# A change to a kernel

A Trainium2 kernel in raw Bass. Each change is traced through the code before it is run; then its result is given, and at the end why.

## The inputs

From the reference program:

~~~python
kernel_name = 'mk_xattn_ffn_d2_seqx_r4_9ff374'
~~~

The reference program's inputs, by name, type and shape:

~~~text
x: float32 [2, 512, 1024]
ctx_4096: float32 [2, 1024, 1024]
mask_BxSxS2_ff0: float32 [2, 512, 1024]
L0_xattn_x1_scale: float32 [1]
L0_xattn_x1_zp: float32 [1]
L0_xattn_x2_scale: float32 [1]
L0_xattn_x2_zp: float32 [1]
L0_ffn_W: float32 [1024, 1024]
L0_ffn_b: float32 [1024]
L0_ffn_A: float32 [8, 16, 1024]
L0_ffn_B: float32 [8, 1024, 16]
L0_ffn_router_W: float32 [8, 1024]
L0_ffn_router_b: float32 [8]
L1_xattn_wq: float32 [1024, 4096]
L1_xattn_wk: float32 [1024, 1024]
L1_xattn_wv: float32 [1024, 1024]
L1_xattn_wo: float32 [4096, 1024]
L1_ffn_W_up: float32 [1024, 1024]
L1_ffn_gate_w: float32 [4, 1024]
L1_ffn_expert_bias: float32 [4]
L1_ffn_lora_A: float32 [4, 8, 1024]
L1_ffn_lora_B: float32 [4, 1024, 8]
~~~

## The kernel

This version passes the check below. Parts that the changes do not touch are left out, as marked.

~~~python
from contextlib import ExitStack
import concourse.bass as bass
from concourse import mybir
F32 = mybir.dt.float32
F32R = mybir.dt.float32r
BF16 = mybir.dt.bfloat16
F16 = mybir.dt.float16
I32 = mybir.dt.int32
ALU = mybir.AluOpType
ACT = mybir.ActivationFunctionType
AX = mybir.AxisListType.X
MAGIC = 12582912.0
EPS = 1e-5
LOWEST = -3.4028234663852886e38
class Signal:
    def __init__(self, nc, ctx, name, order, step=1):
        self.sem = ctx.enter_context(nc.semaphore(name))
        self.step = step
        self.value = {key: (n + 1) * step for n, key in enumerate(order)}
        self.last = len(order) * step
# ... lines 21 to 24 left out
def f32(ap):
    return ap.bitcast(F32)
def mm3(e, dst, lh, ll, rh, rl, start, stop):
    e.matmul(dst, ll, rh, start=start, stop=False)
    e.matmul(dst, lh, rl, start=False, stop=False)
    return e.matmul(dst, lh, rh, start=False, stop=stop)
# ... lines 31 to 39 left out
RAW_SLOT = {key: int(slot) for key, slot in (one.split(":") for one in RAW.split())}
# ... lines 41 to 52 left out
KS = [s for s in range(64) if s // 2 % 2 == 1]
# ... lines 54 to 56 left out
LNS = [(stage, i) for stage in "xfhy" for i in range(8)]
# ... lines 58 to 79 left out
def build_in(nc, ctx, A, out):
    def alloc(stack, name, shape, dt=F32):
        return stack.enter_context(nc.sbuf_tensor(name, shape, dt))
    def signal(name, order, step=1):
        return Signal(nc, ctx, name, list(order), step)
# ... lines 85 to 91 stand in the diff
        return ps[:, b, :]
    def pair(b):
        return fl(ps[:, b:b + 2, :])
    identf = alloc(ctx, "identf", [128, 128])
    sm = alloc(ctx, "sm", [128, 4, 20])
    scal = alloc(ctx, "scal", [128, 16])
    small = alloc(ctx, "small", [128, 176])
    vsc = alloc(ctx, "vsc", [128, 24])
    one = ExitStack()
    x_lo = alloc(one, "x_lo", [128, 4, 1024])
    raw = alloc(one, "raw", [128, 3, 1024])
    spare = alloc(one, "spare", [128, 2, 1024], F32R)
    x_hi = alloc(one, "x_hi", [128, 4, 1024])
    slots = alloc(one, "slots", [128, 8, 2, 1024], F32R)
    wh = alloc(one, "wh", [128, 2, 1024], F32R)
    wl = alloc(one, "wl", [128, 2, 1024], F32R)
    cosk = alloc(one, "cosk", [128, 1024])
    sink = alloc(one, "sink", [128, 1024])
    u_sb = alloc(one, "u_sb", [128, 2, 512])
    t_sb = alloc(one, "t_sb", [128, 512])
    khl = alloc(one, "khl", [128, 2, 2, 512], F32R)
    ctab = alloc(one, "ctab", [128, 1024])
    tmp = alloc(one, "tmp", [128, 3, 1024])
# ... lines 115 to 117 left out
    ts_sb = alloc(one, "ts_sb", [128, 2, 512], F32R)
    l0 = ExitStack()
    identb = alloc(l0, "identb", [128, 128], BF16)
    onesb = alloc(l0, "onesb", [128, 128], BF16)
    bq = alloc(l0, "bq", [128, 8, 1024], BF16)
    a1T = alloc(l0, "a1T", [128, 8, 512], BF16)
# ... lines 124 to 139 stand in the diff
    cosq = alloc(two, "cosq", [128, 512])
    sinq = alloc(two, "sinq", [128, 512])
    psb = alloc(two, "psb", [128, 3, 1024])
# ... lines 143 to 167 stand in the diff
    alloc(three, "pad0", [128, 160])
    raw3a = alloc(three, "raw3a", [128, 1024])
    alloc(three, "pad2", [128, 1024])
    upc = alloc(three, "upc", [128, 1, 2, 1024], F32R)
    alloc(three, "pad3", [128, 2048])
    upd = alloc(three, "upd", [128, 1, 2, 1024], F32R)
    h4 = alloc(three, "h4", [128, 2, 1024])
    x3 = alloc(three, "x3", [128, 3, 1024])
    lbr = alloc(three, "lbr", [128, 1024])
    h4h = alloc(three, "h4h", [128, 2, 8, 128], F32R)
# ... lines 178 to 193 stand in the diff
        s = c % 9
        if s == 6:
            return spare[:, hl, :]
        return slots[:, s if s < 6 else s - 1, hl, :]
    def vhl(o, hl):
        return vhl_sb[:, o, hl, :]
# ... lines 200 to 202 left out
    def split_dst(key, hl):
        n = int(key[1:])
        if key[0] == "c":
            return slot(n, hl)
        return (wl if hl else wh)[:, n % 2, :]
    def raw_src(key):
        n = int(key[1:])
        if key[0] == "x":
            return A["ctx"][n // 8, n % 8]
        if key[0] == "c":
            return A["ctxT"][n // 8, n % 8] if n < 16 else A["W"][n - 16]
        if n < 32:
# ... lines 215 to 223 stand in the diff
        return (wol if hl else woh)[:, key[1] % 2, key[2], :]
    def w_src(key):
        if key[0] == "q":
# ... lines 227 to 229 left out
    def up(k, hl):
        t, j = [(upa, 0), (upa, 1), (upb, 0), (upc, 0), (upf, 0), (upd, 0), (upe, 0), (upe, 1)][k]
        return t[:, j, hl, :]
# ... lines 233 to 277 left out
    t_lt = signal("t_lt", range(2))
    t_fm = signal("t_fm", [(i, nh) for i in range(8) for nh in range(2)])
# ... lines 280 to 294 left out
    v_h = signal("v_h", LNS[:24])
# ... lines 296 to 301 left out
    v_h2 = signal("v_h2", range(8))
# ... lines 303 to 323 left out
    a_khi = signal("a_khi", KS + [(i, j) for i in range(8) for j in range(2)])
# ... lines 325 to 327 left out
    a_h2 = signal("a_h2", range(8))
# ... lines 329 to 342 left out
    p_ku = signal("p_ku", KS)
    p_klo = signal("p_klo", KS)
# ... lines 345 to 349 left out
    p_up = signal("p_up", [k for k in range(8) if k not in UP_ON_DVE])
    p_ag = signal("p_ag", ["ag"])
    p_lb = signal("p_lb", ["lb"])
# ... lines 353 to 360 stand in the diff
    d_h = [signal(f"d_h{w}", range(2), 16) for w in range(4)]
    d_ar = [signal(f"d_ar{r}", [n for n in range(len(W_ORDER)) if W_SLOT[n] == r], 16) for r in range(4)]
# ... lines 363 to 369 stand in the diff
    d_y = [[signal(f"d_y{sl}{nh}", [i for i in range(8) if i % 2 == sl], 16) for nh in range(2)] for sl in range(2)]
    def lo_done(e, key):
        if key[0] == "x":
# ... lines 373 to 382 left out
    def weights_split(e):
        e.wait_ge(p_lo.sem, p_lo.last)
        e.wait_ge(v_lo.sem, v_lo.last)
    def sync_program(e):
# ... lines 387 to 391 left out
        def load(name, dst):
            e.dma_start(dst, A[name]).then_inc(d_const[name].sem, 16)
        def store(s):
            o = s % 2
            dst = (k_d if s in KS else v_d)[s // 32 * 8 + s % 32 // 4, :, :, o * 512:o * 512 + 512]
            if s in KS:
                e.wait_ge(p_klo.sem, p_klo[s])
                e.dma_start(dst, f32(khl[:, o, :, :])).then_inc(d_khl[o].sem, 16)
            else:
                e.wait_ge(v_klo.sem, v_klo[s])
                e.dma_start(dst, vhl_sb[:, o, :, :]).then_inc(d_vhl[o].sem, 16)
        for key in ("w0", "c0", "c1", "w1", "c2", "c3", "c4", "c5", "c6", "c7"):
            load_raw(key)
        load("cosk", cosk[:, :])
        load("sink", sink[:, :])
        load("scal", scal[:, 0:4])
# ... lines 408 to 410 left out
        for i in range(4):
            e.dma_start(x_tile(i), A["x"][i]).then_inc(d_x[i].sem, 16)
        load("identf", identf[:, :])
        load("identb", identb[:, :])
        load("onesb", onesb[:, :])
        for group in steps():
            s = group[0]
            n = s // 2
            if len(group) > 1:
# ... lines 420 to 425 left out
                for r in group[:3]:
                    store(r)
                if s == 0:
                    for i in range(4, 8):
                        e.dma_start(x_tile(i), A["x"][i]).then_inc(d_x[i].sem, 16)
# ... lines 431 to 446 left out
            if s == 55:
                e.wait_ge(v_l0.sem, v_l0[1, 7, 1])
                e.dma_start(ctab[:, :], A["bias"]).then_inc(d_const["bias"].sem, 16)
                load("rw", small[:, 64:128])
                load("rb", small[:, 40:56])
            for r in halves_done(s):
                store(r)
# ... lines 454 to 458 left out
            if s - 1 in KS:
                store(s - 1)
# ... lines 461 to 464 left out
        store(63)
        for c in range(21, 24):
            load_raw(f"c{c}")
        def store_x2(i):
            e.wait_ge(v_x2.sem, v_x2[i, 1])
            e.dma_start(x2_d[i], x_tile(i)).then_inc(d_x[i].sem, 16)
        def store_h(tile):
# ... lines 472 to 488 stand in the diff
                    e.wait_ge(t_s.sem, t_s[16 * (G - 2) + 15])
                e.dma_start(f32(ksb[:, G % 2, :, :]), k_d[G]).then_inc(d_k[G % 2].sem, 16)
        def load_v(G):
            if G < 16:
                if G > 0:
                    e.wait_ge(t_av.sem, t_av[4 * (G - 1) + 3])
                e.dma_start_transpose(vsb[:, :, :], v_d[G].rearrange("p a b -> p (a b)")).then_inc(d_v.sem, 16)
        def turn_p(n):
            H, i = n // 4, n % 4
# ... lines 498 to 504 stand in the diff
            e.wait_ge(d_xs[i % 4].sem, d_xs[i % 4][i // 4])
            if i >= 3:
                e.wait_ge(v_y.sem, v_y[i - 3, 1])
            e.dma_start(x3[:, i % 3, :], x3_d[i]).then_inc(d_x3[i % 3].sem, 16)
        def load_up(k):
# ... lines 510 to 512 left out
                e.wait_ge(p_wlo.sem, p_wlo[W_AT["o", 62, 1]])
            elif k == 1:
                e.wait_ge(p_qlo.sem, p_qlo.last)
# ... lines 516 to 568 stand in the diff
                load_k(p // 4 + 1)
            if 2 * p + 6 < 128:
                load_w(("q", 2 * p + 6))
            if has_wo(p + 1) and p < 62:
                load_w(("o", p + 1, 0))
# ... lines 574 to 586 stand in the diff
                    load_w(("o", p + 2, 0))
                    load_w(("o", p + 2, 1))
                if w == 0 and 1 <= p <= 64 and (p - 1) % 4 == 3:
                    load_v((p - 1) // 4 + 1)
# ... lines 591 to 595 left out
                for i in ([w + 2] if w < 2 and p == 31 else [w - 2] if w >= 2 and p == 30 else []):
                    e.wait_ge(v_max.sem, v_max[124 + i])
                    load_mask(1, i)
# ... lines 599 to 601 left out
                if has_wo(p) and p % 32 == 1 and p > 1:
                    b = p // 32 - 1
                    e.wait_ge(v_xa.sem, v_xa[p, w])
                    e.dma_start(x3_d[4 * b + w], xa[:, w, :]).then_inc(d_xs[w].sem, 16)
                    if b == 0:
                        e.wait_ge(d_xs[w].sem, d_xs[w][0])
                        e.dma_start(xa[:, w, :], x2_d[4 + w]).then_inc(d_xa[w].sem, 16)
            if p == 62:
                e.wait_ge(t_q.sem, t_q.last)
                load("ag", ag_raw[:, :])
            if p == 63:
                e.wait_ge(v_lbz.sem, v_lbz["lbr"])
                load("lb", lbr[0:32, :])
            if p == 64:
                e.wait_ge(t_av.sem, t_av.last)
                load("eb", eb[:, :])
# ... lines 618 to 624 left out
        for sl in range(2):
            for nh in range(2):
                e.wait_ge(d_y[sl][nh].sem, d_y[sl][nh].last)
    def tensor_program(e):
# ... lines 629 to 682 left out
        def turn_tile(key, bk):
            e.wait_ge(v_h.sem, v_h[key])
            for j in range(8):
                m = e.transpose(ps[:, bk + j // 4, j % 4 * 128:j % 4 * 128 + 128], temp(key)[:, j * 128:j * 128 + 128],
                                identf[:, :])
            m.then_inc(t_htr.sem, 1)
        def ffn_turn(tile):
            if 0 < tile < 4 or tile > 4:
                e.wait_ge(v_h2.sem, v_h2[tile - 1])
# ... lines 692 to 704 left out
        def router_end(b):
# ... lines 706 to 710 left out
            else:
                e.wait_ge(v_h2.sem, v_h2[7])
# ... lines 713 to 725 left out
        def lora_t(b):
            if b == 0:
                e.wait_ge(a_hi.sem, a_hi["w32"])
                e.wait_ge(v_lo.sem, v_lo["w32"])
                e.wait_ge(v_l0.sem, v_l0[1, 6, 0])
# ... lines 731 to 742 stand in the diff
        def ffn_half(tile, nh):
            if (tile, nh) == (2, 0):
                e.wait_ge(v_kr.sem, v_kr[63])
            elif (tile, nh) == (2, 1):
                e.wait_ge(v_h2.sem, v_h2[3])
# ... lines 748 to 750 left out
            e.wait_ge(v_h2.sem, v_h2[tile])
            for k in range(8):
                ffn_main(tile, k, nh, FFN_BANKS[tile][nh])
        def ffn_end(tile):
# ... lines 755 to 760 left out
            for nh in range(2):
                mm3(e, bank(FFN_BANKS[tile][nh]), ts_sb[:, 0, i * 128:i * 128 + 128], ts_sb[:, 1, i * 128:i * 128 + 128],
                    wh[:, 1, nh * 512:nh * 512 + 512], wl[:, 1, nh * 512:nh * 512 + 512], False, True
                    ).then_inc(t_fl.sem, 1)
        e.wait_ge(v_h2.sem, v_h2[1])
# ... lines 766 to 813 left out
        def q_part(H, w, bk=5):
# ... lines 815 to 817 left out
            if H % 32 == 0 or H == 1 or (H == 33 and w == 0):
                e.wait_ge(d_h[w].sem, d_h[w][H // 32])
# ... lines 820 to 825 left out
            for k in (2 * w, 2 * w + 1):
                sl = (2 * H + k // 4) % 3
                c = k % 4 * 128
                m = mm3(e, bank(bk), wqh[:, sl, c:c + 128], wql[:, sl, c:c + 128], hT(k, 0), hT(k, 1), k == 0, k == 7)
            m.then_inc(t_q.sem, 1)
        def scores(n):
# ... lines 832 to 841 left out
            for nh in range(2):
                m = mm3(e, bank(n % 2 * 2 + nh), qsb[:, o, 0, i * 128:i * 128 + 128], qsb[:, o, 1, i * 128:i * 128 + 128],
                        ksb[:, G % 2, 0, nh * 512:nh * 512 + 512], ksb[:, G % 2, 1, nh * 512:nh * 512 + 512], True, True)
            m.then_inc(t_s.sem, 1)
        def values(H):
            for i in range(4):
                e.wait_ge(d_pt[i].sem, d_pt[i][H])
            if H % 4 == 0:
                e.wait_ge(d_v.sem, d_v[H // 4])
            if H == 0:
                e.wait_ge(v_klo.sem, v_klo[7, 0])
            else:
# ... lines 854 to 860 stand in the diff
                return
            j, nh = (q - 2) // 2, q % 2
            if i == 0:
# ... lines 864 to 871 left out
            for hd in range(2):
                o = (2 * j + hd) % 3
                m = mm3(e, bank(6 + i % 2), osb[:, o, 0, i * 128:i * 128 + 128], osb[:, o, 1, i * 128:i * 128 + 128],
                        woh[:, nh, hd, :], wol[:, nh, hd, :], hd == 0, hd == 1)
            m.then_inc(t_wo.sem, 1)
        def turn3(i):
            sl = i % 2
            e.wait_ge(v_h4.sem, v_h4[i])
            if i == 0:
                e.wait_ge(v_max.sem, v_max.last)
# ... lines 882 to 887 left out
        def gate(i):
            sl = i % 2
            e.wait_ge(v_h4l.sem, v_h4l[i])
            if i == 0:
                e.wait_ge(p_ag.sem, p_ag["ag"])
                e.wait_ge(v_qr.sem, v_qr.last)
            else:
                e.wait_ge(v_g.sem, v_g[i - 1, 0])
            if i == 2:
                e.wait_ge(v_xa.sem, v_xa.last)
            bk = gate_bank(i)
            for k in range(8):
                e.matmul(ps[:, bk, 0:72], h4h[:, sl, k, :], ag[:, k, :, :].rearrange("p a b -> p (a b)"), start=k == 0,
                         stop=False)
                m = e.matmul(ps[:, bk, 0:36], h4l[:, sl, k, :], ag[:, k, 0, :], start=False, stop=k == 7)
            m.then_inc(t_g.sem, 1)
        def main3(i, k, nh, bk):
# ... lines 905 to 909 left out
            if k == 0:
                if i > 1:
                    e.wait_ge(v_y.sem, v_y[i - 2, nh])
                elif i == 0:
                    e.wait_ge(v_max.sem, v_max.last)
                elif nh == 0:
                    e.wait_ge(v_olo.sem, v_olo.last)
# ... lines 917 to 920 left out
        e.wait_ge(v_h2.sem, v_h2[7])
# ... lines 922 to 957 left out
        for i in range(8):
# ... lines 959 to 967 left out
            else:
                e.wait_ge(v_xa.sem, v_xa.last)
# ... lines 970 to 980 left out
    def vector_program(e):
        def tt(dst, a, b, op):
            return e.tensor_tensor(dst, a, b, op)
        def split_lo(key):
            e.wait_ge(a_hi.sem, a_hi[key])
            tt(split_dst(key, 1), raw[:, RAW_SLOT[key], :], f32(split_dst(key, 0)), ALU.subtract).then_inc(v_lo.sem, 1)
# ... lines 987 to 990 left out
        def layernorm(key, x, dst):
# ... lines 992 to 998 left out
            e.tensor_scalar(c[:, 14:15], c[:, 13:14], EPS, None, ALU.add).then_inc(v_ln.sem, 1)
# ... lines 1000 to 1004 left out
            e.tensor_scalar(c[:, 18:19], c[:, 17:18], -0.5, 1.5, ALU.mult, ALU.add).then_inc(v_ln.sem, 1)
# ... lines 1006 to 1009 left out
        def quantise(key, q, src, rs, z, dst):
            e.tensor_scalar(q, src, scal[:, rs:rs + 1], scal[:, z:z + 1], ALU.mult, ALU.add).then_inc(v_q.sem, 1)
            e.wait_ge(v_q.sem, v_q[key, 0])
            e.tensor_scalar(q, q, MAGIC, MAGIC, ALU.add, ALU.max).then_inc(v_q.sem, 1)
            e.wait_ge(v_q.sem, v_q[key, 1])
            return e.tensor_scalar(dst, q, MAGIC + 255.0, -(MAGIC + 128.0), ALU.min, ALU.add)
        R = small[:, 0:8]
        def kv_end(s):
# ... lines 1018 to 1026 left out
            else:
                e.wait_ge(p_ku.sem, p_ku[KS[KS.index(s) - 1]])
            rope(bank(KV_BANKS[s % 5]), cosk[:, cs], sink[:, cs], u_sb[:, o, :], t_sb[:, :]).then_inc(v_kr.sem, 1)
        def v_scale(s):
            G, o = s // 4, s % 2
            c = vsc[:, 16:24]
            e.reduce_max(c[:, o:o + 1], bank(KV_BANKS[s % 5]), AX, apply_absolute_value=True).then_inc(v_sc.sem, 1)
# ... lines 1034 to 1045 left out
        def v_end(s):
            e.wait_ge(a_vh.sem, a_vh[s])
            e.scalar_tensor_tensor(out=vhl(s % 2, 1), in0=bank(KV_BANKS[s % 5]), scalar=vsc[:, 21:22], in1=vhl(s % 2, 0),
                                   op0=ALU.mult, op1=ALU.subtract).then_inc(v_klo.sem, 1)
        def x_norm(tile):
            e.wait_ge(d_x[tile].sem, d_x[tile]["load"])
            layernorm(("x", tile), x_tile(tile), temp(("x", tile))).then_inc(v_h.sem, 1)
        def x_quantise(tile):
            h = temp(("x", tile))
            e.wait_ge(v_h.sem, v_h["x", tile])
# ... lines 1056 to 1065 left out
        def l0_end(b):
            rows = R[:, 4 * b:4 * b + 4]
            e.wait_ge(a_rs.sem, a_rs[4 * b + 3])
            e.tensor_scalar(rows, rows, scal[:, 7:8], None, ALU.mult).then_inc(v_rows.sem, 1)
            for nh in range(2):
                e.wait_ge(t_l0.sem, t_l0[b, "c", nh])
                e.tensor_scalar(ctab[:, nh * 512:nh * 512 + 512], bank(4 + nh), scal[:, 6:7], scal[:, 9:10], ALU.mult,
                                ALU.add).then_inc(v_ctab.sem, 1)
            for n in range(8):
# ... lines 1075 to 1082 left out
                e.scalar_tensor_tensor(out=q, in0=bank(L0_BANKS[n % 3]), scalar=R[:, tile:tile + 1],
                                       in1=ctab[:, nh * 512:nh * 512 + 512], op0=ALU.add, op1=ALU.add).then_inc(v_l0.sem, 1)
                e.wait_ge(v_l0.sem, v_l0[b, n, 0])
                e.scalar_tensor_tensor(out=xs, in0=q, scalar=scal[:, 8:9], in1=xs, op0=ALU.mult,
                                       op1=ALU.add).then_inc(v_l0.sem, 1)
        def ffn_norm(tile):
            if tile in (3, 4, 5):
                e.wait_ge(t_htr.sem, t_htr["f", {3: 0, 4: 2, 5: 3}[tile]])
            if tile in (0, 4):
                e.wait_ge(v_l0.sem, v_l0[tile // 4, 7, 1])
            layernorm(("f", tile), x_tile(tile), temp(("f", tile))).then_inc(v_h.sem, 1)
# ... lines 1094 to 1110 stand in the diff
            row_sums(4 * b + 3)
            e.wait_ge(v_rt.sem, v_rt[b, 0])
            e.tensor_reduce(small[:, 8:16], small[:, 128:176].rearrange("p (j k) -> p k j", j=6), AX,
                            ALU.add).then_inc(v_rt.sem, 1)
# ... lines 1115 to 1118 left out
        def router_end(b):
            e.wait_ge(t_rt.sem, t_rt[b])
            e.scalar_tensor_tensor(out=small[:, 16:24], in0=ps[:, 7 - b, 0:8], scalar=1.0 / 332.0, in1=small[:, 40:48],
                                   op0=ALU.mult, op1=ALU.add).then_inc(v_rt.sem, 1)
            e.wait_ge(v_rt.sem, v_rt[b, 3])
            e.reduce_max(small[:, 32:33], small[:, 16:24], AX).then_inc(v_rt.sem, 1)
# ... lines 1125 to 1128 left out
            e.tensor_tensor_reduce(out=small[:, 56:64], in0=small[:, 24:32], in1=small[:, 48:56], scale=2.0, scalar=0.0,
                                   op0=ALU.mult, op1=ALU.add, accum_out=small[:, 36:37]).then_inc(v_rt.sem, 1)
            e.wait_ge(v_rt.sem, v_rt[b, 6])
            e.tensor_scalar(small[:, 37 + b:38 + b], small[:, 36:37], small[:, 35:36], None, ALU.mult).then_inc(v_rt.sem, 1)
        def lora_scale(b):
            e.wait_ge(t_lt.sem, t_lt[b])
# ... lines 1135 to 1137 left out
            e.tensor_scalar(u_sb[:, 0, :], bank(7), small[:, 37 + b:38 + b], None, ALU.mult).then_inc(v_ts.sem, 1)
            e.wait_ge(a_ts.sem, a_ts[b])
            tt(ts_sb[:, 1, :], u_sb[:, 0, :], f32(ts_sb[:, 0, :]), ALU.subtract).then_inc(v_tl.sem, 1)
        def ffn_add(tile):
            x = x_tile(tile)
            for nh in range(2):
# ... lines 1144 to 1147 left out
                tt(xs, bank(FFN_BANKS[tile][nh]), xs, ALU.add).then_inc(v_x2.sem, 1)
        def h_norm(tile):
# ... lines 1150 to 1154 left out
            layernorm(("h", tile), x_tile(tile), temp(("h", tile))).then_inc(v_h.sem, 1)
        def h_lo(tile):
            for j in range(2):
                e.wait_ge(a_khi.sem, a_khi[tile, j])
                tt(khl[:, j, 1, :], bank(4 + j), f32(khl[:, j, 0, :]), ALU.subtract).then_inc(v_klo.sem, 1)
# ... lines 1160 to 1166 left out
        tt(scal[:, 8:9], scal[:, 0:1], scal[:, 2:3], ALU.mult).then_inc(v_scal.sem, 1)
# ... lines 1168 to 1267 left out
        def q_end(H, bk=5):
            e.wait_ge(t_q.sem, t_q[H, 3])
            if H == 0:
                e.wait_ge(d_const["cosq"].sem, 16)
                e.wait_ge(d_const["sinq"].sem, 16)
                e.wait_ge(t_fl.sem, t_fl.last)
            else:
                e.wait_ge(p_qlo.sem, p_qlo[H - 1])
            rope(bank(bk), cosq[:, :], sinq[:, :], ua[:, :], ta[:, :]).then_inc(v_qr.sem, 1)
        def scores_max(n):
            H, i = n // 4, n % 4
            c = st[:, H % 4, :]
# ... lines 1280 to 1282 left out
            e.tensor_tensor_reduce(out=psb[:, n % 3, :], in0=pair(n % 2 * 2), in1=mask[:, i, :], scale=1.0, scalar=LOWEST,
                                   op0=ALU.add, op1=ALU.max, accum_out=c[:, i:i + 1]).then_inc(v_max.sem, 1)
            e.wait_ge(v_max.sem, v_max[n])
            e.tensor_scalar(c[:, 4 + i:5 + i], c[:, i:i + 1], -1.0, None, ALU.mult).then_inc(v_nmax.sem, 1)
        def row_scale(n):
            i = n % 4
            c = st[:, n // 4 % 4, :]
# ... lines 1290 to 1293 left out
        def p_lo(n):
            i, r = n % 4, n % 3
            e.wait_ge(a_ph.sem, a_ph[n])
            e.scalar_tensor_tensor(out=pp[:, r, 1024:2048], in0=psb[:, r, :], scalar=st[:, n // 4 % 4, 16 + i:17 + i],
                                   in1=pp[:, r, 0:1024], op0=ALU.mult, op1=ALU.subtract).then_inc(v_pl.sem, 1)
        def o_lo(H):
            e.wait_ge(a_o.sem, a_o[H])
            e.scalar_tensor_tensor(out=osb[:, H % 3, 1, :], in0=bank(4), scalar=vsc[:, H // 4:H // 4 + 1],
                                   in1=f32(osb[:, H % 3, 0, :]), op0=ALU.mult, op1=ALU.subtract).then_inc(v_olo.sem, 1)
        def wo_add(q, i):
            if not has_wo(q):
                return
# ... lines 1306 to 1313 stand in the diff
            if i > 1:
                e.wait_ge(t_h4.sem, t_h4[i - 2])
            layernorm(("y", i), x3[:, i % 3, :], h4[:, i % 2, :]).then_inc(v_h4.sem, 1)
        def h4_lo(i):
            e.wait_ge(a_h4.sem, a_h4[i])
            tt(h4l[:, i % 2, :, :], pair(2).rearrange("p (k t) -> p k t", k=8), f32(h4h[:, i % 2, :, :]),
               ALU.subtract).then_inc(v_h4l.sem, 1)
        def gate(i):
            g = g_sb[:, i % 2, :]
            e.wait_ge(a_g.sem, a_g[i])
            tt(g[:, 32:68], ps[:, gate_bank(i), 0:36], g[:, 68:104], ALU.add).then_inc(v_g.sem, 1)
# ... lines 1325 to 1328 left out
            tt(g[:, 0:4], g[:, 64:68], eb[:, 0:4], ALU.add).then_inc(v_g.sem, 1)
            e.wait_ge(v_g.sem, v_g[i, 1])
            e.reduce_max(g[:, 4:5], g[:, 0:4], AX).then_inc(v_g.sem, 1)
# ... lines 1332 to 1334 left out
            e.tensor_tensor_scan(g[:, 12:16], eb[:, 4:8], g[:, 8:12], 0.0, ALU.mult, ALU.add).then_inc(v_g.sem, 1)
# ... lines 1336 to 1341 left out
            tt(zs[:, i % 2, 0:32].rearrange("p (e r) -> p e r", e=4), g[:, 32:64].rearrange("p (e r) -> p e r", e=4),
# ... lines 1343 to 1352 left out
        for p in range(66):
# ... lines 1354 to 1380 left out
            if p == 63:
                e.wait_ge(t_s.sem, t_s.last)
                e.wait_ge(v_max.sem, v_max.last)
                norm3(0)
                o_lo(62)
                for k in UP_ON_DVE:
                    e.wait_ge(a_up.sem, a_up[k])
                    tt(up(k, 1), raw3(k), f32(up(k, 0)), ALU.subtract).then_inc(v_up.sem, 1)
                e.memset(lbr[:, :], 0.0).then_inc(v_lbz.sem, 1)
            if p == 64:
                e.wait_ge(t_av.sem, t_av.last)
                e.memset(zs[:, :, :], 0.0).then_inc(v_zz.sem, 1)
        for i in range(8):
# ... lines 1394 to 1399 left out
            tt(ztl[:, sl, :], ps[:, 6, 0:128], f32(zth[:, sl, :]), ALU.subtract).then_inc(v_zl.sem, 1)
            if 1 <= i < 7:
                gate(i + 1)
            for nh in range(2):
# ... lines 1404 to 1406 left out
                tt(y[:, sl, nh * 512:nh * 512 + 512], bank(bks[nh]), x3[:, i % 3, nh * 512:nh * 512 + 512],
                   ALU.add).then_inc(v_y.sem, 1)
    def scalar_program(e):
        def split_hi(key):
# ... lines 1411 to 1416 left out
            e.copy(split_dst(key, 0), raw[:, r, :]).then_inc(a_hi.sem, 1)
        def kv_end(s):
            o = s % 2
            if s in KS:
                e.wait_ge(p_ku.sem, p_ku[s])
                if s > 3:
                    e.wait_ge(d_khl[o].sem, d_khl[o][s - 4])
                e.copy(khl[:, o, 0, :], u_sb[:, o, :]).then_inc(a_khi.sem, 1)
            elif o == 1:
                e.wait_ge(v_sc.sem, v_sc[s // 4, 6])
                for r in (s - 1, s):
                    if r > 3:
                        e.wait_ge(d_vhl[r % 2].sem, d_vhl[r % 2][r - 4])
                    e.activation(vhl(r % 2, 0), bank(KV_BANKS[r % 5]), ACT.Copy, scale=vsc[:, 21:22]).then_inc(a_vh.sem, 1)
# ... lines 1431 to 1439 left out
        def a_end(tile):
# ... lines 1441 to 1444 left out
            e.copy(a1T[:, :, i * 128:i * 128 + 128],
                   bank(7).bitcast(BF16).rearrange("p (k t) -> p k t", k=8)).then_inc(a_a1T.sem, 1)
        def ffn_hi(tile):
            bk, i = 4 if tile < 4 else 6, tile % 4
            e.wait_ge(t_htr.sem, t_htr["f", tile])
            if tile == 0:
# ... lines 1451 to 1457 stand in the diff
                         accum_out=small[:, 34:35]).then_inc(a_rt.sem, 1)
        def lora_hi(b):
            e.wait_ge(v_ts.sem, v_ts[b])
            if b:
                e.wait_ge(t_fl.sem, t_fl[3, 1])
            else:
                for o in range(2):
                    e.wait_ge(d_vhl[o].sem, d_vhl[o].last)
            e.copy(ts_sb[:, 0, :], u_sb[:, 0, :]).then_inc(a_ts.sem, 1)
# ... lines 1467 to 1473 stand in the diff
        for group in steps():
            s = group[0]
            if s == 32:
# ... lines 1477 to 1521 left out
        def split_w(key):
# ... lines 1523 to 1532 left out
            else:
                for i in (6, 7):
                    e.wait_ge(d_x[i].sem, d_x[i]["store"])
            e.copy(w_dst(key, 0), araw[:, W_SLOT[n], :]).then_inc(a_whi.sem, 1)
# ... lines 1537 to 1563 left out
        def q_hi(H):
# ... lines 1565 to 1567 left out
            e.copy(qsb[:, H % 2, 0, :], ua[:, :]).then_inc(a_qhi.sem, 1)
# ... lines 1569 to 1574 left out
        def p_hi(n):
            i, r = n % 4, n % 3
            e.wait_ge(v_rs.sem, v_rs[n, 1])
            if n > 2:
                e.wait_ge(d_pt[(n - 3) % 4].sem, d_pt[(n - 3) % 4][(n - 3) // 4])
            e.activation(pp[:, r, 0:1024], psb[:, r, :], ACT.Copy, scale=st[:, n // 4 % 4, 16 + i:17 + i]).then_inc(a_ph.sem, 1)
        def o_hi(H):
# ... lines 1582 to 1585 left out
            e.activation(osb[:, H % 3, 0, :], bank(4), ACT.Copy, scale=vsc[:, H // 4:H // 4 + 1]).then_inc(a_o.sem, 1)
        def h4_hi(i):
# ... lines 1588 to 1592 left out
            e.copy(h4h[:, i % 2, :, :], pair(2).rearrange("p (k t) -> p k t", k=8)).then_inc(a_h4.sem, 1)
        def gate_copy(i):
# ... lines 1595 to 1597 left out
            e.copy(g_sb[:, i % 2, 68:104], ps[:, gate_bank(i), 36:72]).then_inc(a_g.sem, 1)
# ... lines 1599 to 1609 left out
        for p in range(66):
            if p == 64:
                h4_hi(0)
            for w in range(4):
# ... lines 1614 to 1626 left out
                if (p, w) in UP_AT:
                    k = UP_AT[p, w]
                    e.wait_ge(d_r3[UP_SLOT[k]].sem, d_r3[UP_SLOT[k]][k])
                    if k < 5:
                        e.wait_ge(t_q.sem, t_q.last)
# ... lines 1632 to 1635 left out
                    e.copy(up(k, 0), raw3(k)).then_inc(a_up.sem, 1)
# ... lines 1637 to 1642 left out
            if p == 63:
# ... lines 1644 to 1648 left out
                e.copy(ag[:, :, 0, :], ag_raw[:, :].rearrange("p (k m) -> p k m", k=8)).then_inc(a_ag.sem, 1)
            if p == 64:
                e.wait_ge(d_const["lb"].sem, 16)
                e.wait_ge(t_av.sem, t_av.last)
                e.copy(lbh[:, :], lbr[:, :]).then_inc(a_lb.sem, 1)
        for i in range(8):
# ... lines 1655 to 1660 left out
            e.copy(zth[:, i % 2, :], ps[:, 6, 0:128]).then_inc(a_z.sem, 1)
            if 1 <= i < 7:
                gate_copy(i + 1)
    def gpsimd_program(e):
        def split_lo(key):
            e.wait_ge(a_hi.sem, a_hi[key])
            e.tensor_tensor(split_dst(key, 1), raw[:, RAW_SLOT[key], :], f32(split_dst(key, 0)),
                            ALU.subtract).then_inc(p_lo.sem, 1)
        def kv_end(s):
# ... lines 1670 to 1673 left out
            e.tensor_tensor(u, u, t_sb[:, :], ALU.add).then_inc(p_ku.sem, 1)
            e.wait_ge(a_khi.sem, a_khi[s])
            e.tensor_tensor(khl[:, s % 2, 1, :], u, f32(khl[:, s % 2, 0, :]), ALU.subtract).then_inc(p_klo.sem, 1)
        def bias(tile):
            x = x_tile(tile)
            e.wait_ge(v_h.sem, v_h["f", tile])
            if tile == 0:
                e.wait_ge(d_const["bias"].sem, 16)
            e.tensor_tensor(x, x, ctab[:, :], ALU.add).then_inc(p_xb.sem, 1)
# ... lines 1683 to 1691 left out
        def split_w(key):
            n = W_AT[key]
            e.wait_ge(a_whi.sem, a_whi[n])
            e.tensor_tensor(w_dst(key, 1), araw[:, W_SLOT[n], :], f32(w_dst(key, 0)), ALU.subtract).then_inc(p_wlo.sem, 1)
        def q_lo(H):
            e.wait_ge(v_qr.sem, v_qr[H])
            e.tensor_tensor(ua[:, :], ua[:, :], ta[:, :], ALU.add).then_inc(p_qu.sem, 1)
            e.wait_ge(a_qhi.sem, a_qhi[H])
            e.tensor_tensor(qsb[:, H % 2, 1, :], ua[:, :], f32(qsb[:, H % 2, 0, :]), ALU.subtract).then_inc(p_qlo.sem, 1)
# ... lines 1701 to 1709 left out
        for p in range(66):
            for w in range(4):
                if (p == 0 and w < 2) or 1 <= p <= 60 or (61 <= p <= 63 and w < 2):
                    split_w(next(splits))
                if UP_AT.get((p, w)) in p_up.value:
                    k = UP_AT[p, w]
                    e.wait_ge(a_up.sem, a_up[k])
                    e.tensor_tensor(up(k, 1), raw3(k), f32(up(k, 0)), ALU.subtract).then_inc(p_up.sem, 1)
# ... lines 1718 to 1721 left out
            if p == 63:
# ... lines 1723 to 1725 left out
                e.tensor_tensor(ag[:, :, 1, :], ag_raw[:, :].rearrange("p (k m) -> p k m", k=8), f32(ag[:, :, 0, :]),
                                ALU.subtract).then_inc(p_ag.sem, 1)
            if p == 64:
                e.wait_ge(a_lb.sem, a_lb["lb"])
                e.tensor_tensor(lbl[:, :], lbr[:, :], f32(lbh[:, :]), ALU.subtract).then_inc(p_lb.sem, 1)
# ... lines 1731 to 1736 left out
def kernel(**inp):
# ... lines 1738 to 1744 left out
    ctx = f["ctx_4096"]
    def slices(w, n):
        return c(w.reshape(8, 128, n, 128).transpose(2, 1, 0, 3).reshape(n, 128, 1024))
    def rows(w, m):
# ... lines 1749 to 1794 left out
~~~

## The check

Each version is built for the chip and then run in the instruction-level simulator with its race detector on. The run must end, and the outputs must be finite and agree with the reference within bounds. A version can fail by a data race, a semaphore race, a deadlock, NaN or inf, wrong values, a read of memory that it has not written, or a refusal by the build. The simulator fills memory that was never written with NaN and refuses most reads of bytes that still belong to an earlier tile.

## Change 1, to the kernel above

~~~diff
--- before.py
+++ after.py
@@ -85,7 +85,7 @@
     ps = ctx.enter_context(nc.psum_tensor("ps", [128, 8, 512], F32))
     k_d = nc.dram_tensor("k_scratch", [16, 128, 2, 1024], F32, kind="Internal").ap()
     v_d = nc.dram_tensor("v_scratch", [16, 128, 2, 1024], F16, kind="Internal").ap()
-    h_d = nc.dram_tensor("h_scratch", [2, 128, 8, 2, 512], F32, kind="Internal").ap()
+    h_d = nc.dram_tensor("h_scratch", [2, 128, 4, 2, 2, 512], F32, kind="Internal").ap()
     x2_d = nc.dram_tensor("x2_scratch", [8, 128, 1024], F32, kind="Internal").ap()
     x3_d = nc.dram_tensor("x3_scratch", [8, 128, 1024], F32, kind="Internal").ap()
     def bank(b):
@@ -124,16 +124,15 @@
     a_sb = alloc(l0, "a_sb", [128, 2, 1024], BF16)
     l0.close()
     h2 = ExitStack()
-    h2h = alloc(h2, "h2h", [128, 8, 512], F32R)
-    h2l = alloc(h2, "h2l", [128, 8, 512], F32R)
+    h2s = alloc(h2, "h2s", [128, 4, 2, 8, 128], F32R)
     h2.close()
     one.close()
     two = ExitStack()
-    hTa = alloc(two, "hTa", [128, 4, 2, 512], F32R)
+    xa = alloc(two, "xa", [128, 4, 1024])
     wqh = alloc(two, "wqh", [128, 3, 512], F32R)
     wql = alloc(two, "wql", [128, 3, 512], F32R)
     araw = alloc(two, "araw", [128, 4, 512])
-    hTb = alloc(two, "hTb", [128, 2, 2, 512], F32R)
+    hTb = alloc(two, "hTb", [128, 4, 2, 2, 128], F32R)
     woh = alloc(two, "woh", [128, 2, 2, 512], F32R)
     ksb = alloc(two, "ksb", [128, 2, 2, 1024], F32R)
     mask = alloc(two, "mask", [128, 4, 1024])
@@ -143,25 +142,26 @@
     qsb = alloc(two, "qsb", [128, 2, 2, 512], F32R)
     pp = alloc(two, "pp", [128, 3, 2048], F16)
     osb = alloc(two, "osb", [128, 3, 2, 512], F32R)
-    hTc = alloc(two, "hTc", [128, 2, 2, 512], F32R)
+    hTc = alloc(two, "hTc", [128, 4, 2, 2, 128], F32R)
     pT = alloc(two, "pT", [128, 2, 16, 512], F16)
+    st = alloc(two, "st", [128, 4, 20])
+    alloc(two, "pad4", [128, 432])
+    hTa = alloc(two, "hTa", [128, 4, 2, 4, 128], F32R)
     vsb = alloc(two, "vsb", [128, 16, 128], F16)
     wol = alloc(two, "wol", [128, 2, 2, 512], F32R)
     ua = alloc(two, "ua", [128, 512])
     ta = alloc(two, "ta", [128, 512])
-    xa = alloc(two, "xa", [128, 4, 1024])
-    st = alloc(two, "st", [128, 4, 20])
     two.close()
     at_cosq = ExitStack()
     alloc(at_cosq, "pad_cosq", [128, 84 * 256])
     raw3c = alloc(at_cosq, "raw3c", [128, 1024])
     at_cosq.close()
     at_ua = ExitStack()
-    alloc(at_ua, "pad_ua", [128, 184 * 256])
+    alloc(at_ua, "pad_ua", [128, 202 * 256])
     raw3b = alloc(at_ua, "raw3b", [128, 1024])
     at_ua.close()
     three = ExitStack()
-    upa = alloc(three, "upa", [128, 2, 2, 1024], F32R)
+    alloc(three, "pad5", [128, 4096])
     upb = alloc(three, "upb", [128, 1, 2, 1024], F32R)
     ag_raw = alloc(three, "ag_raw", [128, 288])
     ag = alloc(three, "ag", [128, 8, 2, 36], F32R)
@@ -178,16 +178,22 @@
     h4l = alloc(three, "h4l", [128, 2, 8, 128], F32R)
     alloc(three, "pad1", [128, 8192])
     upf = alloc(three, "upf", [128, 1, 2, 1024], F32R)
-    upe = alloc(three, "upe", [128, 2, 2, 1024], F32R)
     lbh = alloc(three, "lbh", [128, 1024], F32R)
     lbl = alloc(three, "lbl", [128, 1024], F32R)
     y = alloc(three, "y", [128, 2, 1024])
+    upe = alloc(three, "upe", [128, 2, 2, 1024], F32R)
+    alloc(three, "pad6", [128, 512])
+    upa = alloc(three, "upa", [128, 2, 2, 1024], F32R)
     zs = alloc(three, "zs", [128, 2, 128])
     zth = alloc(three, "zth", [128, 2, 128], F32R)
     ztl = alloc(three, "ztl", [128, 2, 128], F32R)
     g_sb = alloc(three, "g_sb", [128, 2, 104])
     eb = alloc(three, "eb", [128, 8])
     three.close()
+    def turned(H):
+        return pT[:, 1 - H % 2, :, :]
+    def h2(k, hl):
+        return h2s[:, :, hl, k, :]
     def x_tile(i):
         return x_lo[:, i, :] if i < 4 else x_hi[:, i - 4, :]
     def slot(c, hl):
@@ -215,9 +221,9 @@
             return A["wv" if n % 2 == 0 else "wk"][n % 16 // 2]
         return A["loraA"] if n == 32 else A["loraB"]
     def hT(k, hl):
-        return (hTa if k < 4 else hTb if k < 6 else hTc)[:, k % 4 if k < 6 else k - 6, hl, :]
+        return (hTa if k < 4 else hTb if k < 6 else hTc)[:, :, hl, k % 4 if k < 6 else k - 6, :]
     def hT_part(w):
-        return hTa[:, 2 * w:2 * w + 2, :, :] if w < 2 else (hTb if w == 2 else hTc)[:, :, :, :]
+        return hTa[:, :, :, 2 * w:2 * w + 2, :] if w < 2 else (hTb if w == 2 else hTc)[:, :, :, :, :]
     def w_dst(key, hl):
         if key[0] == "q":
             return (wql if hl else wqh)[:, key[1] % 3, :]
@@ -353,8 +359,8 @@
     d_raw = [signal(f"d_raw{r}", [k for k in RAW_ORDER if RAW_SLOT[k] == r], 16) for r in range(3)]
     d_const = {n: signal(f"d_{n}", [n], 16) for n in ("cosk", "sink", "identf", "identb", "onesb", "scal", "bias", "rw",
                                                       "rb", "cosq", "sinq", "ag", "lb", "eb")}
-    d_x = [signal(f"d_x{i}", ["load", "store"], 16) for i in range(8)]
-    d_khl = [signal(f"d_khl{o}", [s for s in KS if s % 2 == o] + [(i, hl) for i in range(8) for hl in range(2)], 16)
+    d_x = [signal(f"d_x{i}", ["load", "store"] if i > 3 else ["load"], 16) for i in range(8)]
+    d_khl = [signal(f"d_khl{o}", [s for s in KS if s % 2 == o] + [("h", i) for i in range(8)], 16)
              for o in range(2)]
     d_vhl = [signal(f"d_vhl{o}", [s for s in VS if s % 2 == o], 16) for o in range(2)]
     d_pt = [signal(f"d_pt{i}", heads, 16) for i in range(4)]
@@ -363,7 +369,7 @@
     d_k = [signal(f"d_k{r}", [G for G in range(16) if G % 2 == r], 16) for r in range(2)]
     d_v = signal("d_v", range(16), 16)
     d_m = [signal(f"d_m{i}", range(2), 16) for i in range(4)]
-    d_xa = [signal(f"d_xa{i}", range(2), 16) for i in range(4)]
+    d_xa = [signal(f"d_xa{i}", [1], 16) for i in range(4)]
     d_xs = [signal(f"d_xs{i}", range(2), 16) for i in range(4)]
     d_r3 = [signal(f"d_r3{r}", [k for k in range(8) if UP_SLOT[k] == r], 16) for r in range(3)]
     d_x3 = [signal(f"d_x3{r}", [i for i in range(8) if i % 3 == r], 16) for r in range(3)]
@@ -472,17 +478,16 @@
             b, i = tile // 4, tile % 4
             for j in range(2):
                 e.wait_ge(v_klo.sem, v_klo[tile, j])
-                for hl in range(2):
-                    e.dma_start(h_d[b, :, 4 * j:4 * j + 4, hl, i * 128:i * 128 + 128],
-                                f32(khl[:, j, hl, :]).rearrange("p (k t) -> p k t", k=4)).then_inc(d_khl[j].sem, 16)
+                e.dma_start(h_d[b, :, i, j, :, :], f32(khl[:, j, :, :])).then_inc(d_khl[j].sem, 16)
         def load_w(key):
             n = W_AT[key]
             if W_BEFORE[n] is not None:
                 e.wait_ge(p_wlo.sem, p_wlo[W_BEFORE[n]])
             e.dma_start(araw[:, W_SLOT[n], :], w_src(key)).then_inc(d_ar[W_SLOT[n]].sem, 16)
         def load_h(b, w):
-            e.wait_ge(d_khl[w // 2].sem, d_khl[w // 2][4 * b + 3, 1])
-            e.dma_start(f32(hT_part(w)), h_d[b, :, 2 * w:2 * w + 2, :, :]).then_inc(d_h[w].sem, 16)
+            e.wait_ge(d_khl[w // 2].sem, d_khl[w // 2]["h", 4 * b + 3])
+            e.dma_start(f32(hT_part(w)), h_d[b, :, :, w // 2, :, w % 2 * 256:w % 2 * 256 + 256].rearrange(
+                "p i l (k t) -> p i l k t", k=2)).then_inc(d_h[w].sem, 16)
         def load_k(G):
             if G < 16:
                 if G > 1:
@@ -498,7 +503,7 @@
             e.wait_ge(v_pl.sem, v_pl[n])
             if H > 1:
                 e.wait_ge(t_av.sem, t_av[H - 2])
-            e.dma_start_transpose(pT[:, H % 2, :, i * 128:i * 128 + 128], pp[:, n % 3, :]).then_inc(d_pt[i].sem, 16)
+            e.dma_start_transpose(turned(H)[:, :, i * 128:i * 128 + 128], pp[:, n % 3, :]).then_inc(d_pt[i].sem, 16)
         def load_mask(b, i):
             e.dma_start(mask[:, i, :], A["mask"][b * 4 + i]).then_inc(d_m[i].sem, 16)
         def load_x3(i):
@@ -516,53 +521,44 @@
             else:
                 e.wait_ge(v_qr.sem, v_qr.last)
             e.dma_start(raw3(k), A["up"][k]).then_inc(d_r3[UP_SLOT[k]].sem, 16)
-        store_x2(0)
-        store_x2(1)
-        store_x2(2)
         e.wait_ge(t_kv.sem, t_kv[63])
         weights_split(e)
         for n in range(4):
             load_w(("q", n))
-        store_h(0)
-        store_x2(3)
-        store_h(1)
-        store_h(2)
-        store_h(3)
         for i in range(4):
-            e.wait_ge(d_x[i].sem, d_x[i]["store"])
-        e.wait_ge(v_h.sem, v_h["h", 3])
+            store_h(i)
+        e.wait_ge(t_lt.sem, t_lt[1])
+        e.wait_ge(t_fm.sem, t_fm[5, 1])
         load_h(0, 0)
         load_h(0, 1)
         e.wait_ge(t_htr.sem, t_htr["h", 3])
         load_h(0, 3)
         store_x2(4)
         store_x2(5)
-        store_h(4)
-        store_h(5)
         e.wait_ge(v_h.sem, v_h["h", 5])
         for i in (4, 5):
             e.wait_ge(d_x[i].sem, d_x[i]["store"])
         load_h(0, 2)
-        store_x2(6)
         for n in range(4, 6):
             load_w(("q", n))
+        store_h(4)
+        store_x2(6)
+        store_h(5)
         e.wait_ge(t_fl.sem, t_fl.last)
         for o in range(2):
             e.wait_ge(d_khl[o].sem, d_khl[o][62 + o])
+            e.wait_ge(d_vhl[o].sem, d_vhl[o].last)
         load("cosq", cosq[:, :])
         load("sinq", sinq[:, :])
         load_k(0)
+        load_mask(0, 0)
         store_h(6)
-        load_mask(0, 0)
+        load_v(0)
+        store_x2(7)
         store_h(7)
-        store_x2(7)
         for i in range(1, 4):
             load_mask(0, i)
-        for o in range(2):
-            e.wait_ge(d_khl[o].sem, d_khl[o].last)
-            e.wait_ge(d_vhl[o].sem, d_vhl[o].last)
         e.wait_ge(t_htr.sem, t_htr.last)
-        load_v(0)
         turn_p(0)
         for p in range(66):
             if p % 4 == 0:
@@ -574,13 +570,13 @@
                 load_w(("o", p + 1, 1))
             if 2 * p + 7 < 128:
                 load_w(("q", 2 * p + 7))
-            if p == 1:
-                for i in range(4):
-                    e.dma_start(xa[:, i, :], x2_d[i]).then_inc(d_xa[i].sem, 16)
             for w in range(4):
                 if (p, w) == (63, 2):
                     e.wait_ge(v_max.sem, v_max[255])
                     load_x3(0)
+                if (p, w) == (0, 3):
+                    for o in range(2):
+                        e.wait_ge(d_khl[o].sem, d_khl[o].last)
                 if 4 * p + w + 1 < 256:
                     turn_p(4 * p + w + 1)
                 if 61 <= p <= 63 and w == 2:
@@ -731,12 +727,12 @@
                 e.wait_ge(v_rt.sem, v_rt[0, 3])
             e.wait_ge(v_h2.sem, v_h2[4 * b + 3])
             for k in range(8):
-                m = mm3(e, bank(7), wh[:, 0, k * 128:k * 128 + 128], wl[:, 0, k * 128:k * 128 + 128], h2h[:, k, :],
-                        h2l[:, k, :], k == 0, k == 7)
+                m = mm3(e, bank(7), wh[:, 0, k * 128:k * 128 + 128], wl[:, 0, k * 128:k * 128 + 128], h2(k, 0),
+                        h2(k, 1), k == 0, k == 7)
             m.then_inc(t_lt.sem, 1)
         def ffn_main(tile, k, nh, bk):
             i = tile % 4
-            m = mm3(e, bank(bk), h2h[:, k, i * 128:i * 128 + 128], h2l[:, k, i * 128:i * 128 + 128],
+            m = mm3(e, bank(bk), h2s[:, i, 0, k, :], h2s[:, i, 1, k, :],
                     slot(16 + k, 0)[:, nh * 512:nh * 512 + 512], slot(16 + k, 1)[:, nh * 512:nh * 512 + 512], k == 0, False)
             if k == 7:
                 m.then_inc(t_fm.sem, 1)
@@ -854,7 +850,7 @@
                 e.wait_ge(v_olo.sem, v_olo[H - 1])
             for k in range(8):
                 m = mm3(e, bank(4), vsb[:, k, :], vsb[:, 8 + k, :],
-                        pT[:, H % 2, k, :], pT[:, H % 2, 8 + k, :], k == 0, k == 7)
+                        turned(H)[:, k, :], turned(H)[:, 8 + k, :], k == 0, k == 7)
             m.then_inc(t_av.sem, 1)
         def wo_part(q, i):
             if not has_wo(q):
@@ -1094,17 +1090,17 @@
         def ffn_lo(tile):
             bk, i = 4 if tile < 4 else 6, tile % 4
             e.wait_ge(a_h2.sem, a_h2[tile])
-            tt(h2l[:, :, i * 128:i * 128 + 128], pair(bk).rearrange("p (k t) -> p k t", k=8),
-               f32(h2h[:, :, i * 128:i * 128 + 128]), ALU.subtract).then_inc(v_h2.sem, 1)
+            tt(h2s[:, i, 1, :, :], pair(bk).rearrange("p (k t) -> p k t", k=8), f32(h2s[:, i, 0, :, :]),
+               ALU.subtract).then_inc(v_h2.sem, 1)
         def row_sums(tile):
             i = tile % 4
-            rows = slice(i * 128 + (51 if i == 1 else 0), i * 128 + (127 if i == 3 else 128))
+            rows = slice(51 if i == 1 else 0, 127 if i == 3 else 128)
             c = small[:, 112 + 16 * i:128 + 16 * i]
             e.wait_ge(v_h2.sem, v_h2[tile])
             if tile == 5:
                 e.wait_ge(v_rt.sem, v_rt[0, 1])
-            e.tensor_reduce(c[:, 0:8], f32(h2h[:, :, rows]), AX, ALU.add)
-            m = e.tensor_reduce(c[:, 8:16], f32(h2l[:, :, rows]), AX, ALU.add)
+            e.tensor_reduce(c[:, 0:8], f32(h2s[:, i, 0, :, rows]), AX, ALU.add)
+            m = e.tensor_reduce(c[:, 8:16], f32(h2s[:, i, 1, :, rows]), AX, ALU.add)
             if i == 3:
                 m.then_inc(v_rt.sem, 1)
         def router(b):
@@ -1306,8 +1302,8 @@
             nh = q % 2
             xs = xa[:, i, nh * 512:nh * 512 + 512]
             e.wait_ge(t_wo.sem, t_wo[q, i])
-            if (q - 2) % 32 == 0:
-                e.wait_ge(d_xa[i].sem, d_xa[i][(q - 2) // 32])
+            if q == 34:
+                e.wait_ge(d_xa[i].sem, d_xa[i][1])
             tt(xs, bank(6 + i % 2), xs, ALU.add).then_inc(v_xa.sem, 1)
         def norm3(i):
             e.wait_ge(d_x3[i % 3].sem, d_x3[i % 3][i])
@@ -1451,7 +1447,7 @@
                 e.wait_ge(t_l0.sem, t_l0.last)
             elif tile > 3:
                 e.wait_ge(t_fm.sem, t_fm[tile - 4, 1])
-            e.copy(h2h[:, :, i * 128:i * 128 + 128], pair(bk).rearrange("p (k t) -> p k t", k=8)).then_inc(a_h2.sem, 1)
+            e.copy(h2s[:, i, 0, :, :], pair(bk).rearrange("p (k t) -> p k t", k=8)).then_inc(a_h2.sem, 1)
         def router_exp(b):
             e.wait_ge(v_rt.sem, v_rt[b, 5])
             e.activation(small[:, 24:32], small[:, 16:24], ACT.Exp, bias=small[:, 33:34],
@@ -1467,7 +1463,7 @@
         def h_hi(tile):
             e.wait_ge(t_htr.sem, t_htr["h", tile])
             for j in range(2):
-                e.wait_ge(d_khl[j].sem, d_khl[j][(tile - 1, 1) if tile else 62 + j])
+                e.wait_ge(d_khl[j].sem, d_khl[j][("h", tile - 1) if tile else 62 + j])
                 e.copy(khl[:, j, 0, :], bank(4 + j)).then_inc(a_khi.sem, 1)
         for key in SPLIT_ORDER[:10]:
             split_hi(key)
~~~

### Trace

1. Hunks in order.
   - `h_d` becomes [2,128,4,2,2,512].
   - `h2h`/`h2l` become one `h2s`.
   - `xa` takes `hTa`'s old place. `hTa`, `st`, `vsb`, `wol`, `ua`, `ta`, `upa` and `upe` move, and `pad_ua` is 202 KiB.
   - `turned` swaps the `pT` halves, and `h2`, `hT` and `hT_part` are re-indexed.
   - `d_x`, `d_khl` and `d_xa` get shorter orders.
   - `store_h`, `load_h` and `turn_p` change.
   - The sync prologue is reordered, the stores of x2 tiles 0–3 go, and the `xa` load at `p == 1` goes.
   - A `d_khl` wait is added at (0,3).
   - The `lora_t`, `ffn_main`, `values`, `ffn_lo`, `row_sums`, `wo_add`, `ffn_hi` and `h_hi` operands or waits follow.

2. Offsets in KiB from the start of `one`: `x_lo` 0–16, `raw` 16–28, `spare` 28–36, `x_hi` 36–52, `slots` 52–116, `wh`/`wl` 116–132, `cosk`/`sink` 132–140, `u_sb` 140–144, `t_sb` 144–146, `khl` 146–154, `ctab` 154–158, `tmp` 158–170. Lines 115–117 are left out. If they add no lasting bytes, `ts_sb` is 170–174 and `h2s` 174–206, 8 KiB a tile. The constants agree: `pad4` ends `st` (172) at exactly 174. `h2s` has the 32 KiB of the old pair.

3. `two`: `xa` 0–16, `hTb` 36–44, `woh` 44–52, `ksb` 52–68, `mask` 68–84, `cosq` 84 (matches `pad_cosq`), `pp` 108–120, `osb` 120–132, `hTc` 132–140, `pT` 140–172, `st` 172–172.3, `hTa` 174–190, `vsb` 190–194, `wol` 194–202, `ua` 202, `ta` 204–206. `pad_ua` = 202 puts `raw3b` on `ua`/`ta`, as 184 did before. The end, 206, equals the end of `h2s`, so there is no growth.

4. Does `xa` hold x2 without a load? `xa[:, i, :]` and `x_lo[:, i, :]` are the same bytes, and `ffn_add` writes `xs` of `x_tile` in place. Nothing in `two` or `three` (`pad5`) now writes 0–16 before `wo_add`. The writer and the next user are both VectorE, and `h_norm` must read the tile between them. The first wait is now `if q == 34: e.wait_ge(d_xa[i].sem, d_xa[i][1])`, with order `[1]`, so 16. The only remaining load, `x2_d[4 + w]` at p = 33, gives 16. The count agrees.

5. Do the h shapes agree? `store_h` writes `h_d[b, :, i, j, :, :]` = [128,2,512] from `khl[:, j, :, :]`, the same shape. `load_h` w = 0: j = 0, columns 0–255, k 0–1, into `hTa[:, :, :, 0:2, :]` = [128,4,2,2,128]. w = 1: columns 256–511, k 2–3. w = 3: j = 1, k 6–7 into `hTc`. All match `hT(k, hl)`, whose free order is tile then t, the same 512 tokens as before. The `hTa` destination merges to an (i l) step of 512 with runs of 256, so the extra dim is not a real one.

6. Moving operands `hT(k, 0)` and `h2(k, 0)` are [128,4,128] against a flat [128,512] bank. Both hold 512 elements with unit innermost step, and partitions come from dim 0 alone, as the Trainium skill's "SBUF — State Buffer" requires. Whether the builder wants equal ranks, the Trainium skill does not say; this stays a small residue.

7. Is `hTa` written over live `h2s`? It covers slots i = 0, 1, holding tiles 4 and 5. Sync waits `t_lt[1]` (the LoRA read of all four tiles) and `t_fm[5, 1]` (the main reads). VectorE also reads there in `row_sums(5)`, which carries no increment. `t_lt[1]` follows `v_h2[7]`, posted by `ffn_lo(7)`. VectorE's queue is strict FIFO, so sums placed before `ffn_lo(7)` are covered. The call sites are left out; `router` calls only `row_sums(4 * b + 3)`, so the earlier ones are issued elsewhere. No printed line shows a violation.

8. `turned`: even heads use 156–172, odd heads 140–156. `turn_p(0)` overwrites `ctab`, `tmp` and part of `ts_sb`. Before it come `t_fl.last`, `d_vhl[o].last` and `t_htr.last`, which end the uses of `ts_sb`, the V stores and `tmp`. Head 1 starts at `turn_p(4)`, issued at (0,3), and covers `khl`; the added wait on `d_khl[o].last` stands just above it. `values` uses `turned(H)` too, and the reuse wait `t_av[H - 2]` keeps parity.

9. `vsb` at 190 lies on tile 6 of `h2s`. `load_v(0)` is after `t_fl.last`, which needs the LoRA scale, hence the router sums. `d_vhl.last` precedes it, so `v_d` has landed. `wol` is written after ScalarE's split, which waits for the stores of x2 tiles 6 and 7, later than all FFN reads. `ua`/`ta` follow `t_fl.last` in `q_end`. `st` at 172 is first written by VectorE after that same wait, so `ts_sb` is dead. Closed.

10. `three`: `lbh` 140, `lbl` 144, `y` 148–156, `upe` 156–172, `pad6` to 174, `upa` 174–190, `zs` 190–191, `zth`, `ztl`, `g_sb`, `eb` to about 193.9. `upe` lay on the even-head half before and does again; `lbh`/`lbl`/`y` stay on the odd half. `upa` lies on `hTa`, and `if k < 5: e.wait_ge(t_q.sem, t_q.last)` guards it. The `zs` memset and `eb` load follow `t_av.last`, which frees `vsb`.

11. Can the reordered sync queue deadlock? The wait on `v_h["h", 5]` now precedes `store_h(4)`. `h_norm(5)` can need at most `h_lo(4)`, which needs `a_khi[4]`, which needs `d_khl["h", 3]`: issued earlier. `store_x2(6)` precedes `store_h(5)`; `ffn_add(6)` can need `h_lo(5)`, hence `("h", 4)`, issued just before. `t_fl.last` needs at most `h_lo(6)`, hence `("h", 5)`, issued. `store_h(6)` and `store_x2(7)` then precede `store_h(7)`. `t_fm[5, 1]` needs nothing sync issues later that is printed. No cycle.

12. Semaphores: `d_khl` has 16 K stores plus 8 h stores per parity, one increment each. `h_hi` waits `("h", tile - 1)` before rewriting `khl`, so one h store is in flight per semaphore. `d_x[0..3]` has only "load"; the printed "store" uses are tiles 4–7.

13. `row_sums`: slices 51–128 for i = 1 and 0–127 for i = 3 inside the tile equal the old column ranges.

14. Nothing traced fails. The riskiest access is `load_h(0, 0)` onto `h2s`, closed by `e.wait_ge(t_lt.sem, t_lt[1])` and `t_fm[5, 1]`. The residue is the hidden place of `row_sums(5)` and the rank of the moving operands. A pass is forecast.

Verdict before the run: it passes the check (chance of passing: 80 in 100).

### Result

The version read memory that it had not written, or went out of bounds.

~~~text
RuntimeError: Attempt to read data for sbuf tensor xa (id: 33) accessed memory that's potentially conflicting with
  - x_lo (line 82, 
~~~

## Trying a fix

The message, cut after "line 82,", says that a read through `xa` met bytes still held by `x_lo`. `ffn_add` last wrote x2 tiles 0–3 through `x_tile`, that is `x_lo`. The change puts `xa` on those bytes (0–16 KiB) and removes the four loads at `p == 1`, which used to be the first writes through `xa`. So `wo_add` at q = 2 runs `tt(xs, bank(6 + i % 2), xs, ALU.add)` and reads its `xs` through a tensor that nothing has written. Step 4 checked equal addresses, not ownership. This repair uses one tensor for data that stays in place. Binding `xa` to `x_lo` covers `wo_add`, the stores and the load at p = 33 together, whereas reloading would undo the change's aim. A placeholder must keep the 16 KiB in `two`.

~~~diff
--- before.py
+++ after.py
@@ -129,5 +129,6 @@
     one.close()
     two = ExitStack()
-    xa = alloc(two, "xa", [128, 4, 1024])
+    alloc(two, "pad_xa", [128, 4, 1024])
+    xa = x_lo
     wqh = alloc(two, "wqh", [128, 3, 512], F32R)
     wql = alloc(two, "wql", [128, 3, 512], F32R)
~~~

`x_lo` has the same shape, dtype and start as `xa`, so every index and address stays, and the first `wo_add` reads bytes written under the same tensor. The placeholder keeps all offsets in `two`; no count changes. The run already passed the early loads onto `h2s`. What remains is a hidden later fault: order between the layernorm reads and `wo_add`, both on VectorE, or the moved tensors of `three`. Chance of passing: 85 in 100.

The patched version passed the check.

The pass confirms that the ownership refusal is gone. The patched version was not run on a chip. Addresses, instructions and waits stay as they were, so the patch only quiets the check while the program does the same as before. It gives up no overlap and no part of the change. The cause's "at q = 2" rests partly on the left-out `has_wo`, although the removed wait on `(q - 2) // 32` makes it likely.

## Why change 1 failed

The deciding rule comes from the check: most reads of bytes that still belong to an earlier tile are refused, whatever the later tile's address. Before the change, the loads from `x2_d` wrote `xa` first, and the `d_xa` wait held VectorE for them. The code writes and then updates the same bytes on VectorE, with the wait of `h_norm` on `v_x2` between them, so on the code alone a chip would read the intended x2; no chip run shows it.

The trace in hindsight. Step 4 went wrong. It saw the point exactly, "`xa[:, i, :]` and `x_lo[:, i, :]` are the same bytes", and closed on equal addresses and a common engine. The text of the check, the two `alloc` lines with `one.close()` between them, the removed loads at `p == 1`, the writes of `ffn_add` through `x_tile` and the read of `wo_add` through `xa` were enough to forecast the refusal before the run.

Step 14's "Nothing traced fails" is false for that reason, and so is its forecast of a pass. It named `load_h(0, 0)` as the riskiest access. That one is a write through the new name, while `xa` was traced in step 4 as read without a write of its own.

To carry over. When a change deletes the load that fills a buffer because an earlier, closed allocation left the data at the same address, check under which tensor name those bytes were last written; this simulator refuses most reads under the new name.
